# A change to a kernel

A Trainium2 kernel in raw Bass. Each change is traced through the code before it is run; then its result is given, and at the end why.

## The inputs

From the reference program:

~~~python
kernel_name = 'mk_flamingo_gated_d1_seqx_r4_5f5b74'
~~~

The reference program's inputs, by name, type and shape:

~~~text
x: float32 [4, 512, 512]
ctx_2048: float32 [4, 1024, 512]
g_xattn: float32 [1]
g_ffn: float32 [1]
L0_xattn_Wq: float32 [512, 512]
L0_xattn_bq: float32 [512]
L0_xattn_Wkv: float32 [512, 1024]
L0_xattn_bkv: float32 [1024]
L0_xattn_Wp: float32 [512, 512]
L0_xattn_bp: float32 [512]
L0_ffn_w1: float32 [2048, 512]
L0_ffn_b1: float32 [2048]
L0_ffn_ln_g: float32 [2048]
L0_ffn_ln_b: float32 [2048]
L0_ffn_w2: float32 [512, 2048]
L0_ffn_b2: float32 [512]
~~~

## The kernel

This version passes the check below. Parts that the changes do not touch are left out, as marked.

~~~python
from contextlib import ExitStack
import numpy as np
import concourse.bass as bass
from concourse import mybir
F32 = mybir.dt.float32
BF16 = mybir.dt.bfloat16
FP16 = mybir.dt.float16
U16 = mybir.dt.uint16
U8 = mybir.dt.uint8
ALU = mybir.AluOpType
ACT = mybir.ActivationFunctionType
AX_X = mybir.AxisListType.X
RADD = bass.bass_isa.ReduceOp.add
RMAX = bass.bass_isa.ReduceOp.max
P = 128
C = 512
CT = C // P
H = 16
D = C // H
ROWS = 4 * 512
KEYS = 4 * 1024
QT = ROWS // P
KT = KEYS // P
INNER = 2048
IT = INNER // P
EPS = 1e-5
QK_SCALE = float(np.float32(1.0) / np.float32(np.sqrt(D)))
ROUND = 1.5 * 2.0 ** 23
UP16S = 1536.0
LOG255 = float(np.log(255.0))
UNITS = H * QT
WIDTHS = (1536, 1536, 1024)
STARTS = (0, 1536, 3072)
WIDEST = max(WIDTHS)
NCH = len(WIDTHS)
def ds(start, size):
    return bass.ds(start, size)
def after(eng, sem, value):
    if not isinstance(value, int) or value > 0:
        eng.wait_ge(sem, value)
def pipelined(eng, total, unroll, lag, step):
    for g in range(total + lag):
        step(g, g % unroll)
def live(g, total):
    return not isinstance(g, int) or 0 <= g < total
def unit_head(g):
    return g >> 4
def heads(ap):
    return ap.rearrange("p (h d) -> p h d", d=D)
def part(parts, a):
    return parts[:, a * CT:(a + 1) * CT, :].rearrange("p k c -> p (k c)")
def per_head(ap):
    return ap.unsqueeze(2).to_broadcast([P, H, D])
class Core:
    def __init__(self, nc, stack, stage):
        self.nc, self.stack, self.stage = nc, stack, stage
    def sb(self, name, shape, dt):
        return self.stack.enter_context(self.nc.sbuf_tensor(f"{self.stage}_{name}", shape, dt))
    def ps(self, name, shape, dt):
        return self.stack.enter_context(self.nc.psum_tensor(f"{self.stage}_{name}", shape, dt))
    def sem(self, name):
        return self.stack.enter_context(self.nc.semaphore(f"{self.stage}_{name}"))
def keep_alloc(c):
    return {
        "ident32": c.sb("ident32", [P, P], F32),
        "identb": c.sb("identb", [P, P], BF16),
        "ident16": c.sb("ident16", [P, P], FP16),
        "sv": c.sb("sv", [P, C], F32),
        "v_max": c.sb("v_max", [P, C], F32),
        "nsq": c.sb("nsq", [P, UNITS], F32),
        "w_step": c.sb("w_step", [P, 2], F32),
        "w1T": c.sb("w1T", [P, CT, INNER], BF16),
        "w2T": c.sb("w2T", [P, IT, C], BF16),
        "w_scale": c.sb("w_scale", [P, 2], F32),
    }
def project_queries(nc, t, kept, next_loads):
    with ExitStack() as stack:
        c = Core(nc, stack, "q")
        wq = c.sb("wq", [P, CT, C], F32)
        bq = c.sb("bq", [P, C], F32)
        X_BUFS = 4
        x_in = [c.sb(f"x_in{i}", [P, C], F32) for i in range(X_BUFS)]
        inT = [c.sb(f"inT{i}", [P, CT, P], F32) for i in range(2)]
        norm = [c.sb(f"norm{i}", [P, C], F32) for i in range(2)]
        raw = [c.sb(f"raw{i}", [P, C], F32) for i in range(2)]
        scaled = [c.sb(f"scaled{i}", [P, C], F32) for i in range(2)]
        q_int = [c.sb(f"q_int{i}", [P, C], BF16) for i in range(2)]
        q_stage = c.sb("q_stage", [P, H // 4, ROWS], BF16)
        small = c.sb("small", [P, 3, H], F32)
# ... lines 90 to 98 stand in the diff
        total = c.sb("total", [P, 2], F32)
        total_all = c.sb("total_all", [P, 2], F32)
        ps_in = [c.ps(f"ps_in{i}", [P, CT, P], F32) for i in range(2)]
        ps_q = [c.ps(f"ps_q{i}", [P, C], F32) for i in range(2)]
        ps_t = [c.ps(f"ps_t{i}", [P, CT, P], BF16) for i in range(2)]
        q_weights_in = c.sem("q_weights_in")
        x_loaded = [c.sem(f"x_loaded{i}") for i in range(X_BUFS)]
        w_loaded = [c.sem(f"w_loaded{i}") for i in range(2)]
        w_summed = c.sem("w_summed")
        q_stored = c.sem("q_stored")
        last_q_stored = c.sem("last_q_stored")
        const = c.sem("const")
        ident_math = c.sem("ident_math")
        stats_ready = c.sem("stats_ready")
        rstd_ready = c.sem("rstd_ready")
        var_ready = c.sem("var_ready")
        sd_ready = c.sem("sd_ready")
        xn_ready = c.sem("xn_ready")
        x_turned = c.sem("x_turned")
        x_kept = c.sem("x_kept")
        q_ready = c.sem("q_ready")
        q_math = c.sem("q_math")
        qint_ready = c.sem("qint_ready")
        q_turned = c.sem("q_turned")
        q_kept = c.sem("q_kept")
        total_ready = c.sem("total_ready")
        total_all_ready = c.sem("total_all_ready")
        w_math = c.sem("w_math")
        x_tiles = t["x"].rearrange("b (i p) c -> p (b i) c", p=P)
        w_pieces = [t["L0_ffn_w1"].rearrange("(i p) c -> p i c", p=P),
                    t["L0_ffn_w2"].rearrange("o (j c) -> (o j) c", c=C).rearrange("(i p) c -> p i c", p=P)]
        QPER = 6
        def store_queries(eng, i, stored):
            eng.wait_ge(q_kept, (i + 1) * QT // 4)
            part = slice(i * ROWS // 4, (i + 1) * ROWS // 4)
            for g in range(H // 4):
                eng.dma_start(t["q_ints"][4 * g:4 * g + 4, :, part].rearrange("h d r -> (h d) r"),
                              q_stage[:, g, part]).then_inc(stored, 16)
        with nc.Block() as block:
            @block.sync
            def _(sp):
                def load_x(g, s):
                    after(sp, xn_ready, g - X_BUFS + 1)
                    sp.dma_start(x_in[s][:, :], x_tiles[:, ds(g, 1), :]).then_inc(x_loaded[s], 16)
                def load_pieces(g, s):
                    after(sp, w_summed, 2 * (g - 1))
                    for w in range(2):
                        sp.dma_start(w_in[w][s][:, :], w_pieces[w][:, ds(g, 1), :]).then_inc(w_loaded[s], 16)
                load_x(0, 0)
                load_x(1, 1)
                sp.dma_start(wq[:, :, :], t["L0_xattn_Wq"].rearrange("(k p) n -> p k n", p=P)).then_inc(q_weights_in, 16)
                sp.dma_start(bq[:, :], t["L0_xattn_bq"].partition_broadcast(P)).then_inc(q_weights_in, 16)
                load_x(2, 2)
                load_x(3, 3)
                load_pieces(0, 0)
                load_pieces(1, 1)
                for g in range(X_BUFS, QT, X_BUFS):
                    for s in range(X_BUFS):
                        load_x(g + s, s)
                        load_pieces(g + (s - 2), s % 2)
                for g in range(QT - 2, QT):
                    load_pieces(g, g % 2)
                for buffer, source, sem in next_loads:
                    sp.dma_start(buffer, source).then_inc(sem, 16)
                store_queries(sp, 3, last_q_stored)
                sp.wait_ge(q_stored, 16 * 3 * (H // 4))
                sp.wait_ge(last_q_stored, 16 * (H // 4))
            @block.tensor
            def _(pe):
                pe.wait_ge(const, 1)
                pe.wait_ge(q_weights_in, 32)
                def step(g, s):
                    if live(g - 1, QT):
                        r = (s - 1) % 2
                        after(pe, xn_ready, g)
                        after(pe, x_kept, g - 2)
                        for k in range(CT):
                            last = pe.transpose(ps_in[r][:, k, :], norm[r][:, k * P:(k + 1) * P], kept["ident32"][:, :])
                        last.then_inc(x_turned, 1)
                    if live(g - 2, QT):
                        after(pe, x_kept, g - 1)
                        after(pe, q_math, QPER * (g - 4) + 1)
                        for k in range(CT):
                            last = pe.matmul(ps_q[s][:, :], inT[s][:, k, :], wq[:, k, :], start=(k == 0), stop=(k == CT - 1))
                        last.then_inc(q_ready, 1)
                    if live(g - 5, QT):
                        r = (s - 5) % 2
                        after(pe, qint_ready, g - 4)
                        after(pe, q_kept, g - 6)
                        for k in range(CT):
                            last = pe.transpose(ps_t[r][:, k, :], q_int[r][:, k * P:(k + 1) * P], kept["identb"][:, :])
                        last.then_inc(q_turned, 1)
# ... lines 191 to 202 stand in the diff
                    if live(g - 1, QT):
                        r = (s - 1) % 2
                        after(act, x_turned, g)
                        after(act, q_ready, g - 2)
                        act.copy(inT[r][:, :, :], ps_in[r][:, :, :]).then_inc(x_kept, 1)
                    if live(g, QT):
                        for w in range(2):
                            act.activation(w_abs[w][:, :], w_in[w][s][:, :], ACT.Abs,
                                           accum_out=sums[:, w, ds(g, 1)]).then_inc(w_summed, 1)
                    if live(g - 6, QT):
                        after(act, q_turned, g - 5)
                        act.copy(q_stage[:, :, ds((g - 6) * P, P)], ps_t[s][:, 0:CT, :]).then_inc(q_kept, 1)
                pipelined(act, QT, 2, 7, step)
            @block.gpsimd
            def _(pool):
                pool.memset(kept["ident32"][:, :], 0.0).then_inc(ident_math, 1)
                pool.wait_ge(ident_math, 1)
# ... lines 220 to 235 stand in the diff
                    x_now_loaded, loads = x_loaded[s], 4 * (g - s) + 16
                    s = s % 2
                    r = s
                    done = QPER * (g - 4)
                    if live(g - 4, QT):
                        after(dve, q_ready, g - 3)
                        after(dve, q_math, done)
                        dve.tensor_tensor(raw[r][:, :], ps_q[r][:, :], bq[:, :], ALU.add).then_inc(q_math, 1)
                    if live(g, QT):
                        dve.wait_ge(x_now_loaded, loads)
                        after(dve, var_ready, g)
                        after(dve, xn_ready, g - 1)
                        dve.bn_stats(stats[:, :], x_now[:, :]).then_inc(stats_ready, 1)
                    if live(g - 4, QT):
# ... lines 250 to 258 stand in the diff
                        dve.wait_ge(q_math, done + 2)
                        dve.tensor_scalar(small[:, 1, :], small[:, 0, :], QK_SCALE, 1.0 / 127.0, ALU.mult, ALU.mult).then_inc(q_math, 1)
                    if live(g, QT):
                        dve.bn_aggr(mv[:, s, :], stats[:, :]).then_inc(var_ready, 1)
                    if live(g - 4, QT):
                        dve.wait_ge(q_math, done + 3)
                        dve.tensor_scalar(small[:, 1, :], small[:, 1, :], 1e-8, None, ALU.max).then_inc(q_math, 1)
                    if live(g - 1, QT):
                        dve.wait_ge(rstd_ready, g)
                        after(dve, x_turned, g - 2)
                        dve.tensor_scalar(norm[1 - s][:, :], x_last[:, :], mv[:, 1 - s, 0:1], rstd[:, 1 - s:2 - s],
                                          ALU.subtract, ALU.mult).then_inc(xn_ready, 1)
                    if live(g - 4, QT):
                        dve.wait_ge(q_math, done + 4)
                        dve.tensor_copy(sq_tiles[:, :, ds(g - 4, 1)].rearrange("p h a -> p (h a)"), small[:, 1, :])
                        dve.reciprocal(small[:, 2, :], small[:, 1, :]).then_inc(q_math, 1)
                        dve.wait_ge(q_math, done + 5)
                        dve.scalar_tensor_tensor(heads(scaled[r][:, :]), heads(raw[r][:, :]), QK_SCALE, per_head(small[:, 2, :]),
                                                 ALU.mult, ALU.mult).then_inc(q_math, 1)
                        dve.wait_ge(q_math, done + 6)
                        after(dve, q_turned, g - 5)
                        dve.tensor_scalar(q_int[r][:, :], scaled[r][:, :], ROUND, -ROUND, ALU.add, ALU.add).then_inc(qint_ready, 1)
                pipelined(dve, QT, X_BUFS, 7, step)
                dve.wait_ge(qint_ready, QT)
                dve.tensor_scalar(kept["nsq"][:, :], sq[:, :], -1.0, None, ALU.mult)
                dve.wait_ge(w_summed, 2 * QT)
                dve.tensor_reduce(total[:, :], sums[:, :, :], AX_X, ALU.add).then_inc(total_ready, 1)
                dve.wait_ge(total_all_ready, 1)
                dve.tensor_scalar(kept["w_step"][:, :], total_all[:, :], 1.0 / (INNER * C), EPS, ALU.mult, ALU.max).then_inc(w_math, 1)
                dve.wait_ge(w_math, 1)
                dve.reciprocal(kept["w_scale"][:, :], kept["w_step"][:, :])
def tiles_and_pieces(t):
    return (t["ctx_2048"].rearrange("b (i p) c -> p (b i) c", p=P),
            t["L0_ffn_w1"].rearrange("(i p) c -> p i c", p=P),
            t["L0_ffn_w2"].rearrange("(i p) (j c) -> p i j c", p=P, c=C))
def project_keys_values(nc, t, kept, wkv, bkv, weights_in, ctx_in, ctx_loaded, w_in, w_loaded, k_first, q_first):
    with ExitStack() as stack:
        c = Core(nc, stack, "kv")
        BLOCKS = 3 * CT // 2
        inT = [c.sb(f"inT{i}", [P, CT, P], F32) for i in range(2)]
        raw = [c.sb(f"raw{i}", [P, C], F32) for i in range(2)]
        norm = [c.sb(f"norm{i}", [P, C], F32) for i in range(2)]
        kq = [c.sb(f"kq{i}", [P, C], F32) for i in range(2)]
        rest = [c.sb(f"rest{i}", [P, C], F32) for i in range(2)]
        parts = [c.sb(f"parts{i}", [P, 3 * CT, P], BF16) for i in range(2)]
        small = c.sb("small", [P, 3, H], F32)
        v_max = kept["v_max"]
        v_low = c.sb("v_low", [P, C], F32)
        GRP = 8
        v_stage = [c.sb(f"v_stage{i}", [P, H, GRP, D], F32) for i in range(2)]
        k_stage = [c.sb(f"k_stage{i}", [P, 3 * CT, 2 * P], BF16) for i in range(2)]
        tern = [c.sb(f"tern{i}", [P, C], BF16) for i in range(2)]
        ps_in = [c.ps(f"ps_in{i}", [P, CT, P], F32) for i in range(2)]
        ps_k = c.ps("ps_k", [P, C], F32)
        ps_v = c.ps("ps_v", [P, C], F32)
        ps_t = [c.ps(f"ps_t{i}", [P, BLOCKS, P], BF16) for i in range(2)]
        ps_w = [c.ps(f"ps_w{i}", [P, CT, P], BF16) for i in range(2)]
        k_stored = [c.sem(f"k_stored{i}") for i in range(2)]
        v_stored = [c.sem(f"v_stored{i}") for i in range(2)]
        ctx_turned = c.sem("ctx_turned")
        ctx_kept = c.sem("ctx_kept")
        k_ready = c.sem("k_ready")
        v_ready = c.sem("v_ready")
        kv_math = c.sem("kv_math")
        hi_ready = c.sem("hi_ready")
        rest_ready = c.sem("rest_ready")
        mid_ready = c.sem("mid_ready")
        parts_ready = c.sem("parts_ready")
        parts_turned = c.sem("parts_turned")
        parts_kept = c.sem("parts_kept")
        w_math = c.sem("w_math")
        tern_ready = c.sem("tern_ready")
        w_turned = c.sem("w_turned")
        w_kept = c.sem("w_kept")
        v_math = c.sem("v_math")
        v_biased = c.sem("v_biased")
        q_loaded = c.sem("q_loaded")
        ctx_tiles, w1_pieces, w2_pieces = tiles_and_pieces(t)
        UNROLL = 8
        NPER = 9
        K_STORES, V_STORES = 4, 4
        with nc.Block() as block:
            @block.sync
            def _(sp):
                def step(g, s):
                    if live(g, KT) and live(g - 2, KT):
                        after(sp, ctx_turned, g - 1)
                        sp.dma_start(ctx_in[s % 2][:, :], ctx_tiles[:, ds(g, 1), :]).then_inc(ctx_loaded[s % 2], 16)
                        piece = w2_pieces[:, ds((g - s) >> 3, 1), s // 2, :] if s % 2 else w1_pieces[:, ds(g >> 1, 1), :]
                        after(sp, tern_ready, g - 1)
                        sp.dma_start(w_in[s % 2][:, :], piece).then_inc(w_loaded[s % 2], 16)
                    i, j = (g - 3) // GRP - 1, (g - 3) % GRP
                    if 0 <= i < KT // GRP - 1 and j < V_STORES:
                        store_values(i, j)
                    if g == KT + 3:
                        for j in range(V_STORES):
                            store_values(KT // GRP - 1, j)
                    if s % 2 and live(g - 4, KT):
                        cols, slot = ds((g - 5) * P, 2 * P), (s - 4) % 4 // 2
                        after(sp, parts_kept, 2 * (g - 3))
                        for a in range(3):
                            sp.dma_start(k_first[a * D:(a + 1) * D, cols],
                                         k_stage[slot][0:D, a * CT, :]).then_inc(k_stored[slot], 16)
                        sp.dma_start(t["k_parts"][:, :, cols].rearrange("n p r -> p n r"),
                                     k_stage[slot][:, :, :]).then_inc(k_stored[slot], 16)
# ... lines 364 to 370 left out
                for g in range(KT + 6):
                    step(g, g % UNROLL)
# ... lines 373 to 377 left out
            def _(pe):
                pe.wait_ge(weights_in, 32)
                def step(g, s):
                    if live(g, KT):
                        pe.wait_ge(ctx_loaded[s % 2], 8 * (g - s % 2) + 16)
                        after(pe, ctx_kept, g - 1)
                        for k in range(CT):
                            last = pe.transpose(ps_in[s % 2][:, k, :], ctx_in[s % 2][:, k * P:(k + 1) * P], kept["ident32"][:, :])
                        last.then_inc(ctx_turned, 1)
                    if live(g - 2, KT):
                        after(pe, tern_ready, g - 1)
                        after(pe, w_kept, g - 3)
                        for k in range(CT):
                            last = pe.transpose(ps_w[s % 2][:, k, :], tern[s % 2][:, k * P:(k + 1) * P], kept["identb"][:, :])
                        last.then_inc(w_turned, 1)
                    if live(g - 1, KT):
                        r = (s - 1) % 2
                        after(pe, ctx_kept, g)
                        after(pe, v_biased, g - 1)
                        for k in range(CT):
                            last = pe.matmul(ps_v[:, :], inT[r][:, k, :], wkv[:, k, C:2 * C], start=(k == 0), stop=(k == CT - 1))
                        last.then_inc(v_ready, 1)
                        after(pe, kv_math, NPER * (g - 2) + 3 if live(g - 2, KT) else 0)
                        for k in range(CT):
                            last = pe.matmul(ps_k[:, :], inT[r][:, k, :], wkv[:, k, 0:C], start=(k == 0), stop=(k == CT - 1))
                        last.then_inc(k_ready, 1)
                    if live(g - 3, KT):
                        r = (s - 3) % 2
                        after(pe, parts_ready, g - 2)
                        for half in range(2):
                            after(pe, parts_kept, 2 * (g - 4) + half + 1 if live(g - 4, KT) else 0)
                            for n in range(BLOCKS):
                                last = pe.transpose(ps_t[half][:, n, :], parts[r][:, half * BLOCKS + n, :], kept["identb"][:, :])
                            last.then_inc(parts_turned, 1)
                for g in range(KT + 5):
                    step(g, g % UNROLL)
            @block.scalar
            def _(act):
                def step(g, s):
                    if live(g, KT):
                        after(act, ctx_turned, g + 1)
                        after(act, k_ready, g - 1)
                        act.copy(inT[s % 2][:, :, :], ps_in[s % 2][:, :, :]).then_inc(ctx_kept, 1)
                    if live(g - 4, KT):
                        r = (s - 4) % 4
                        if r % 2 == 0 and live(g - 8, KT):
                            after(act, k_stored[r // 2], K_STORES * (4 * (g - r) - 16))
                        for half in range(2):
                            after(act, parts_turned, 2 * (g - 4) + half + 1)
                            act.copy(k_stage[r // 2][:, half * BLOCKS:(half + 1) * BLOCKS, (r % 2) * P:(r % 2 + 1) * P],
                                     ps_t[half][:, :, :]).then_inc(parts_kept, 1)
                    if live(g - 2, KT):
                        r = (s - 2) % UNROLL
                        after(act, w_turned, g - 1)
                        if r % 2:
                            act.copy(kept["w2T"][:, r // 2 * CT:(r // 2 + 1) * CT, ds((g - 2 - r) * (P // UNROLL), P)],
                                     ps_w[s % 2][:, :, :]).then_inc(w_kept, 1)
                        else:
                            act.copy(kept["w1T"][:, :, ds((g - 2) * (P // 2), P)], ps_w[s % 2][:, :, :]).then_inc(w_kept, 1)
                    if live(g - 2, KT):
                        r = (s - 2) % 2
                        after(act, kv_math, NPER * (g - 1))
                        after(act, parts_turned, 2 * (g - 3) if live(g - 3, KT) else 0)
                        act.copy(part(parts[r], 0), kq[r][:, :]).then_inc(hi_ready, 1)
                        after(act, rest_ready, g - 1)
                        act.copy(part(parts[r], 1), rest[r][:, :]).then_inc(mid_ready, 1)
                for g in range(KT + 5):
                    step(g, g % UNROLL)
            @block.gpsimd
            def _(pool):
                def step(g, s):
                    if live(g - 2, KT):
                        r = (s - 2) % 2
                        after(pool, hi_ready, g - 1)
                        after(pool, parts_ready, g - 3)
                        pool.tensor_tensor(rest[r][:, :], kq[r][:, :], part(parts[r], 0), ALU.subtract).then_inc(rest_ready, 1)
                        after(pool, mid_ready, g - 1)
                        pool.tensor_tensor(part(parts[r], 2), rest[r][:, :], part(parts[r], 1), ALU.subtract).then_inc(parts_ready, 1)
                for g in range(KT + 5):
                    step(g, g % UNROLL)
            @block.vector
            def _(dve):
# ... lines 460 to 463 left out
                def step(g, s):
                    if live(g - 1, KT):
# ... lines 466 to 468 left out
                        dve.tensor_scalar(w_in[r][:, :], w_in[r][:, :], scale, ROUND, ALU.mult, ALU.add).then_inc(w_math, 1)
# ... lines 470 to 476 left out
                        dve.tensor_tensor(v_tile, heads(ps_v[:, :]), heads(bkv[:, C:2 * C]), ALU.add).then_inc(v_biased, 1)
                        dve.wait_ge(w_math, 2 * g - 1)
                        dve.tensor_scalar(w_in[r][:, :], w_in[r][:, :], -ROUND, -1.0, ALU.add, ALU.max).then_inc(w_math, 1)
                        dve.wait_ge(v_biased, g)
                        dve.tensor_tensor(heads(v_max[:, :]), v_tile, heads(v_max[:, :]), ALU.max).then_inc(kv_math, 1)
                        dve.scalar_tensor_tensor(heads(v_low[:, :]), v_tile, -1.0, heads(v_low[:, :]), ALU.mult, ALU.max).then_inc(kv_math, 1)
# ... lines 483 to 489 left out
                        dve.tensor_tensor(raw[r][:, :], ps_k[:, :], bkv[:, 0:C], ALU.add).then_inc(kv_math, 1)
# ... lines 491 to 494 left out
                        dve.tensor_scalar(small[:, 1, :], small[:, 0, :], 1.0 / 127.0, 1e-8, ALU.mult, ALU.max).then_inc(kv_math, 1)
                        dve.wait_ge(kv_math, done + 5)
                        dve.reciprocal(small[:, 2, :], small[:, 1, :]).then_inc(kv_math, 1)
                        dve.wait_ge(kv_math, done + 6)
                        dve.tensor_tensor(heads(norm[r][:, :]), heads(raw[r][:, :]), per_head(small[:, 2, :]), ALU.mult).then_inc(kv_math, 1)
                        dve.wait_ge(kv_math, done + 7)
                        dve.tensor_scalar(norm[r][:, :], norm[r][:, :], ROUND, -ROUND, ALU.add, ALU.add).then_inc(kv_math, 1)
                        dve.wait_ge(kv_math, done + 8)
                        after(dve, parts_ready, g - 2)
                        dve.tensor_tensor(heads(kq[r][:, :]), heads(norm[r][:, :]), per_head(small[:, 1, :]), ALU.mult).then_inc(kv_math, 1)
                for g in range(KT + 5):
                    step(g, g % UNROLL)
def attend(nc, t, kept, o_sum, den, k_first, q_first):
    with ExitStack() as stack:
# ... lines 509 to 554 left out
        with nc.Block() as block:
# ... lines 556 to 587 left out
            def _(pe):
# ... lines 589 to 591 left out
                def step(g, s):
                    slot, at = s // QT, (s % QT) * P
                    r = (s - V_LAG) % UNROLL
                    if live(g, UNITS) and s % QT == 0:
                        after(pe, kq_loaded[slot], ((g >> 5) + slot) * KQ_LOADS)
                    for j in range(NCH):
                        if live(g, UNITS):
                            buffer = scores[(s * NCH + j) % 2]
                            after(pe, scaled_ready, g * NCH + (j - 1))
                            for x in range(0, WIDTHS[j], 512):
                                last = pe.matmul(buffer[:, x:x + 512], q_head[slot][:, at:at + P],
                                                 k_head[slot][:, STARTS[j] + x:STARTS[j] + x + 512], start=True, stop=True)
                            last.then_inc(scores_ready, 1)
                        if j == 0 and live(g - V_LAG, UNITS):
                            after(pe, o_kept, g - V_LAG - 1)
                            keep_clock(ps_o[r % 2], slot, at, 3)
                        if j == 1 and live(g - V_LAG, UNITS):
                            if r % QT == 0:
                                pe.wait_ge(v_ready, unit_head(g - V_LAG) + 1)
                            pe.wait_ge(probs_ready, (g - V_LAG) * PIECES + PIECES)
                            for k in range(KT):
                                last = pe.matmul(ps_o[r % 2][:, 0:D], probsT[r % C_BUFS][:, k, :],
                                                 v_head[r // QT][:, k * D:(k + 1) * D], start=(k == 0), stop=(k == KT - 1))
                            last.then_inc(pv_ready, 1)
                        if j == 2 and live(g - V_LAG, UNITS):
                            after(pe, o_kept, g - V_LAG)
                            keep_clock(ps_o[(r + 1) % 2], slot, at, 3)
                pipelined(pe, UNITS, UNROLL, V_LAG, step)
            @block.vector
            def _(dve):
                for g in range(UNITS):
                    u = g % S_BUFS
                    after(dve, pairs_ready, g - S_BUFS + 1)
                    for j in range(NCH):
                        dve.wait_ge(scores_ready, g * NCH + (j + 1))
                        dve.tensor_scalar(scaled[u][:, STARTS[j]:STARTS[j] + WIDTHS[j]], scores[(g * NCH + j) % 2][:, 0:WIDTHS[j]],
                                          kept["nsq"][:, g:g + 1], None, ALU.mult, ALU.min,
                                          accum_out=low[u][:, j:j + 1]).then_inc(scaled_ready, 1)
                    if g == V_FIRST - 1:
                        dve.wait_ge(v_max_all, 1)
                        dve.tensor_scalar(kept["sv"][:, :], v_top[:, :], 1.0 / 127.0, 1e-8, ALU.mult, ALU.max).then_inc(sv_ready, 1)
                        dve.wait_ge(sv_ready, 1)
                        dve.reciprocal(v_inv[:, :], kept["sv"][:, :]).then_inc(inv_ready, 1)
            @block.gpsimd
            def _(pool):
                def lowest(g):
# ... lines 638 to 643 left out
                    pool.tensor_scalar(bias_row[:, u:u + 1], low_row[:, :], 1.0, LOG255, ALU.mult, ALU.add).then_inc(row_ready, 1)
# ... lines 645 to 652 left out
                def scale_values(h):
# ... lines 654 to 656 left out
                    pool.tensor_tensor(raw, raw, v_inv[:, h * D:(h + 1) * D].unsqueeze(1).to_broadcast([P, KT, D]),
                                       ALU.mult).then_inc(v_scaled, 1)
# ... lines 659 to 669 left out
            def _(act):
                def quantise_values(h):
                    act.wait_ge(v_scaled, h + 1)
                    act.activation(v_raw[:, :], v_raw[:, :], ACT.Copy, bias=ROUND).then_inc(v_upped, 1)
                    act.wait_ge(v_upped, h + 1)
                    after(act, pv_ready, (h - 1) * QT)
                    act.activation(v_head[h % 2][:, :], v_raw[:, :], ACT.Copy, bias=-ROUND).then_inc(v_ready, 1)
                for g in range(UNITS + O_LAG):
# ... lines 678 to 686 left out
                    if live(g, UNITS):
# ... lines 688 to 691 left out
                        act.activation(pairs[g % R_BUFS][:, :].bitcast(U8).rearrange("p (c two) -> p two c", two=2),
                                       scaled[u][:, :].rearrange("p (two c) -> p two c", two=2), ACT.Exp,
                                       bias=bias_row[:, u:u + 1], scale=-1.0, accum_out=den[:, g:g + 1]).then_inc(pairs_ready, 1)
def mix(nc, t, kept, o_sum, den, ints_T, step_1, next_loads):
    with ExitStack() as stack:
# ... lines 697 to 716 left out
        sd = c.sb("sd", [P, GRP], F32)
# ... lines 718 to 722 left out
        const = c.sem("const")
# ... lines 724 to 736 left out
        sd_ready = c.sem("sd_ready")
# ... lines 738 to 744 left out
        with nc.Block() as block:
# ... lines 746 to 761 left out
            def _(pool):
                pool.wait_ge(p_step_ready, 2)
                steps = p_step[:, 1, :].rearrange("p (h i) -> p h i", i=QT)
                def step(g, s):
                    if live(g, QT):
                        after(pool, out_ready, g - 1)
                        pool.tensor_tensor(heads(scaled[s % 2][:, :]), heads(o_sum[:, ds(g * C, C)]),
                                           steps[:, :, ds(g, 1)].to_broadcast([P, H, D]), ALU.mult).then_inc(scaled_ready, 1)
                        pool.wait_ge(scaled_ready, g + 1)
                        after(pool, out_turned, g - 1)
                        pool.tensor_tensor(out[s % 2][:, :], scaled[s % 2][:, :], kept["sv"][:, :], ALU.mult).then_inc(out_ready, 1)
                pipelined(pool, QT, GRP, GRP, step)
            @block.tensor
            def _(pe):
                pe.wait_ge(loaded, 48)
                def step(g, s):
                    if live(g, QT):
                        after(pe, out_kept, g - 1)
                        pe.wait_ge(out_ready, g + 1)
                        for k in range(CT):
                            last = pe.transpose(ps_in[s % 2][:, k, :], out[s % 2][:, k * P:(k + 1) * P], kept["ident32"][:, :])
                        last.then_inc(out_turned, 1)
                    if live(g - 1, QT):
                        r = (s - 1) % 2
                        after(pe, biased_ready, g - 2)
                        after(pe, out_kept, g)
                        for k in range(CT):
                            last = pe.matmul(ps_p[r][:, :], outT[r][:, k, :], wp[:, k, :], start=(k == 0), stop=(k == CT - 1))
                        last.then_inc(proj_ready, 1)
                    if live(g - N_LAG, QT):
                        after(pe, ints_kept, g - N_LAG - 1)
                        after(pe, upped_ready, g - N_LAG + 1)
                        for k in range(CT):
                            last = pe.transpose(ps_n[s % 2][:, k, :], upped[(s - N_LAG) % GRP][:, k * P:(k + 1) * P], kept["ident16"][:, :])
                        last.then_inc(ints_turned, 1)
                pipelined(pe, QT, GRP, N_LAG, step)
            @block.scalar
            def _(act):
                act.wait_ge(loaded, 48)
                act.activation(gate_tanh[:, :], gate[:, :], ACT.Tanh).then_inc(gate_ready, 1)
                act.wait_ge(const, 1)
                def step(g, s):
                    if live(g, QT):
                        after(act, proj_ready, g - 1)
                        after(act, out_turned, g + 1)
                        act.copy(outT[s % 2][:, :, :], ps_in[s % 2][:, :, :]).then_inc(out_kept, 1)
                    if live(g - N_LAG, QT):
                        after(act, ints_turned, g - N_LAG + 1)
                        act.activation(ints_T[:, :, ds((g - N_LAG) * P, P)], ps_n[s % 2][:, :, :], ACT.Copy,
                                       bias=-UP16S).then_inc(ints_kept, 1)
                    if live(g - 1, QT):
                        i = (s - 1) % GRP
                        act.wait_ge(centred_ready, g)
                        after(act, dev_ready, g - 2)
                        act.activation(squares[i % 2][:, :], centred[i][:, :], ACT.Square, accum_out=dev[:, i:i + 1]).then_inc(dev_ready, 1)
                    if s == 0 and live(g - 1, QT):
                        act.wait_ge(dev_ready, g)
                        act.activation(sd[:, :], dev[:, :], ACT.Sqrt, bias=eps_sq[:, 0:1], scale=(1.0 + EPS) / C).then_inc(sd_ready, 1)
                pipelined(act, QT, GRP, N_LAG, step)
            @block.vector
            def _(dve):
                dve.memset(eps_sq[:, :], EPS * EPS).then_inc(const, 1)
                dve.reciprocal(p_step[:, 0, :], den[:, :]).then_inc(p_step_ready, 1)
# ... lines 825 to 827 left out
                def step(g, s):
                    if live(g, QT):
# ... lines 830 to 832 left out
                        dve.tensor_tensor(biased[s % 2][:, :], ps_p[s % 2][:, :], bp[:, :], ALU.add).then_inc(biased_ready, 1)
                        dve.wait_ge(x_loaded[s], 4 * (g - s) + 16)
                        dve.wait_ge(biased_ready, g + 1)
                        dve.scalar_tensor_tensor(x1, biased[s % 2][:, :], gate_tanh[:, 0:1], x_in[s][:, :],
                                                 ALU.mult, ALU.add, accum_out=row_sum[:, s:s + 1]).then_inc(x_ready, 1)
                        dve.wait_ge(x_ready, g + 1)
                        after(dve, centred_ready, g - GRP + 1)
                        dve.tensor_scalar(mean[:, s:s + 1], row_sum[:, s:s + 1], 1.0 / C, None, ALU.mult).then_inc(mean_ready, 1)
# ... lines 841 to 846 left out
                    if s == GRP - 1 and live(g, QT):
                        group = g >> 2
                        done = group * RPER
                        dve.wait_ge(sd_ready, group + 1)
                        dve.reciprocal(row[:, 1, :], sd[:, :]).then_inc(row_math, 1)
                        dve.wait_ge(row_math, done + 1)
                        dve.wait_ge(max_ready, g + 1)
                        dve.tensor_tensor(row[:, 2, :], row[:, 1, :], row[:, 0, :], ALU.mult).then_inc(row_math, 1)
                        dve.wait_ge(row_math, done + 2)
                        dve.tensor_scalar(row[:, 3, :], row[:, 2, :], 1e-5, 1.0 / 127.0, ALU.max, ALU.mult).then_inc(row_math, 1)
                        dve.wait_ge(row_math, done + 3)
                        dve.tensor_scalar(step_1[:, ds(g - s, GRP)], row[:, 3, :], kept["w_step"][:, 0:1], None, ALU.mult)
                        dve.reciprocal(row[:, 4, :], row[:, 3, :]).then_inc(row_math, 1)
                        dve.wait_ge(row_math, done + 4)
                        dve.tensor_tensor(row[:, 5, :], row[:, 1, :], row[:, 4, :], ALU.mult).then_inc(row_math, 1)
                        dve.wait_ge(row_math, done + 5)
                        for i in range(GRP):
                            after(dve, ints_turned, g - 2 * GRP + 2 + i)
                            dve.tensor_scalar(upped[i][:, :], centred[i][:, :], row[:, 5, i:i + 1], UP16S,
                                              ALU.mult, ALU.add).then_inc(upped_ready, 1)
                pipelined(dve, QT, GRP, GRP, step)
def feed_forward(nc, t, kept, x1, ints_T, step_1, rows, loaded):
    with ExitStack() as stack:
# ... lines 870 to 875 left out
        eps = c.sb("eps", [P, 1], F32)
# ... lines 877 to 886 left out
        sd = c.sb("sd", [P, GRP], F32)
        rstd = c.sb("rstd", [P, GRP], F32)
# ... lines 889 to 897 left out
        const = c.sem("const")
# ... lines 899 to 905 left out
        sd_ready = c.sem("sd_ready")
        rstd_ready = c.sem("rstd_ready")
# ... lines 908 to 924 left out
        with nc.Block() as block:
# ... lines 926 to 986 left out
            def _(act):
                act.wait_ge(loaded, 80)
                act.activation(gate_tanh[:, :], gate[:, :], ACT.Tanh).then_inc(gate_ready, 1)
                act.wait_ge(const, 2)
                def round_(G, _):
                    if live(G - 1, NG):
                        act.wait_ge(dev_ready, G * GRP)
                        act.activation(sd[:, :], dev[:, :], ACT.Sqrt, bias=eps[:, 0:1], scale=1.0 / INNER).then_inc(sd_ready, 1)
                    if live(G - 2, NG):
                        act.wait_ge(y_sq_ready, (G - 1) * GRP)
                        act.activation(rms[:, :], y_sq[:, :], ACT.Sqrt, bias=eps[:, 0:1], scale=1.0 / INNER).then_inc(rms_ready, 1)
                    if live(G - 1, NG):
                        for i in range(GRP):
                            act.wait_ge(shift_ready, G)
                            after(act, upped_ready, (G - 2) * GRP + (i + 1))
                            act.activation(act_out[i][:, :], pre[i][:, :], ACT.Identity, bias=shift[:, i:i + 1],
                                           scale=rstd[:, i:i + 1]).then_inc(norm_ready, 1)
                    if live(G, NG):
# ... lines 1005 to 1011 left out
                        for i in range(GRP):
                            after(act, dev_ready, first + i)
                            act.wait_ge(mean_ready, first + i + 1)
                            act.activation(squares[:, :], pre[i][:, :], ACT.Square, bias=mean_neg[:, i:i + 1],
# ... lines 1016 to 1025 left out
            def _(pool):
                pool.memset(inv_n[:, :], -1.0 / INNER).then_inc(const, 1)
                pool.wait_ge(const, 2)
                pool.wait_ge(loaded, 80)
                def round_(G, _):
                    if live(G - 1, NG):
                        pool.wait_ge(mean_ready, G * GRP)
                        pool.wait_ge(rstd_ready, G)
                        pool.tensor_tensor(shift[:, :], mean_neg[:, :], rstd[:, :], ALU.mult).then_inc(shift_ready, 1)
                        for i in range(GRP):
                            pool.wait_ge(norm_ready, (G - 1) * GRP + (i + 1))
                            pool.tensor_tensor(act_out[i][:, :], act_out[i][:, :], ln_g[:, :], ALU.mult).then_inc(gain_ready, 1)
                    if live(G, NG):
                        for i in range(GRP):
                            pool.wait_ge(gelu_ready, G * GRP + (i + 1))
                            pool.tensor_tensor(mean_neg[:, i:i + 1], h_sum[:, i:i + 1], inv_n[:, i:i + 1], ALU.mult).then_inc(mean_ready, 1)
                pipelined(pool, NG, 1, 3, round_)
            @block.vector
            def _(dve):
                dve.memset(eps[:, :], EPS).then_inc(const, 1)
                dve.wait_ge(loaded, 80)
                dve.wait_ge(gate_ready, 1)
                def round_(G, _):
                    if live(G - 1, NG):
                        dve.wait_ge(sd_ready, G)
                        dve.reciprocal(rstd[:, :], sd[:, :]).then_inc(rstd_ready, 1)
                    if live(G - 2, NG):
# ... lines 1053 to 1055 left out
                        dve.reciprocal(row[:, 0, :], rms[:, :]).then_inc(row_math, 1)
                        dve.wait_ge(y_max_ready, first + GRP)
                        dve.wait_ge(row_math, done + 1)
                        dve.tensor_tensor(row[:, 1, :], row[:, 0, :], y_max[:, :], ALU.mult).then_inc(row_math, 1)
                        dve.wait_ge(row_math, done + 2)
                        dve.tensor_scalar(row[:, 2, :], row[:, 1, :], 1e-5, 1.0 / 127.0, ALU.max, ALU.mult).then_inc(row_math, 1)
                        dve.wait_ge(row_math, done + 3)
                        dve.reciprocal(row[:, 3, :], row[:, 2, :]).then_inc(row_math, 1)
                        dve.tensor_scalar(step_2[:, :], row[:, 2, :], kept["w_step"][:, 1:2], None, ALU.mult).then_inc(row_math, 1)
                        dve.wait_ge(row_math, done + 5)
                        dve.tensor_tensor(row[:, 4, :], row[:, 0, :], row[:, 3, :], ALU.mult).then_inc(row_math, 2)
                        dve.wait_ge(row_math, done + 7)
                    def quantise(i):
                        if live(G - 2, NG):
                            tile = (G - 2) * GRP + i
                            after(dve, ints_turned, 2 * (tile - 1))
                            dve.tensor_scalar(upped[i % 2][:, :], act_out[i][:, :], row[:, 4, i:i + 1], UP16S,
                                              ALU.mult, ALU.add).then_inc(upped_ready, 1)
                    def keep(i):
                        if live(G - 2, NG):
                            tile = (G - 2) * GRP + i
                            after(dve, out_ready, tile - GRP + 1)
                            for half in range(2):
                                dve.wait_ge(ints_turned, 2 * tile + 1 + half)
                                dve.tensor_scalar(intsT2[i][:, half * (IT // 2):(half + 1) * (IT // 2), :], ps_t[half][:, :, :],
                                                  -UP16S, None, ALU.add).then_inc(ints_kept, 1)
                    def first_product(i):
                        if live(G, NG):
# ... lines 1084 to 1086 left out
                            for j in range(NB):
                                dve.wait_ge(h_ready, tile * NB + (j + 1))
                                dve.scalar_tensor_tensor(pre[i][:, j * C:(j + 1) * C], ps_h[j][:, :], step_1[:, ds(at, 1)],
                                                         b1[:, j * C:(j + 1) * C], ALU.mult, ALU.add).then_inc(pre_ready, 1)
                    def offset(i):
                        if live(G - 1, NG):
                            tile = (G - 1) * GRP + i
                            dve.wait_ge(gain_ready, tile + 1)
                            dve.tensor_tensor(act_out[i][:, :], act_out[i][:, :], ln_b[:, :], ALU.add).then_inc(y_ready, 1)
# ... lines 1096 to 1098 left out
                    def second_product(i):
                        if live(G - 2, NG):
# ... lines 1101 to 1103 left out
                            dve.scalar_tensor_tensor(biased[:, :], ps_o[i % 2][:, :], step_2[:, i:i + 1], b2[:, :],
                                                     ALU.mult, ALU.add).then_inc(biased_ready, 1)
                            dve.wait_ge(biased_ready, tile + 1)
                            dve.scalar_tensor_tensor(x1[:, ds(tile * C, C)], biased[:, :], gate_tanh[:, 0:1], x1[:, ds(tile * C, C)],
                                                     ALU.mult, ALU.add).then_inc(result_ready, 1)
# ... lines 1109 to 1191 left out
~~~

## The check

Each version is built for the chip and then run in the instruction-level simulator with its race detector on. The run must end, and the outputs must be finite and agree with the reference within bounds. A version can fail by a data race, a semaphore race, a deadlock, NaN or inf, wrong values, a read of memory that it has not written, or a refusal by the build. The simulator fills memory that was never written with NaN and refuses most reads of bytes that still belong to an earlier tile.

## Change 1, to the kernel above

~~~diff
--- before.py
+++ after.py
@@ -90,9 +90,9 @@
         sq = c.sb("sq", [P, UNITS], F32)
         stats = c.sb("stats", [P, 6], F32)
         mv = c.sb("mv", [P, 2, 2], F32)
-        sd = c.sb("sd", [P, 2], F32)
         rstd = c.sb("rstd", [P, 2], F32)
-        eps = c.sb("eps", [P, 1], F32)
+        var = c.sb("var", [P, 2], F32)
+        power = c.sb("power", [P, 1], F32)
         w_in = [[c.sb(f"w{w}_in{i}", [P, C], F32) for i in range(2)] for w in (1, 2)]
         w_abs = [c.sb(f"w_abs{i}", [P, C], BF16) for i in range(2)]
         sums = c.sb("sums", [P, 2, QT], F32)
@@ -191,12 +191,7 @@
                 pipelined(pe, QT, 2, 7, step)
             @block.scalar
             def _(act):
-                act.wait_ge(const, 2)
-                def step(g, s):
-                    if live(g, QT):
-                        after(act, var_ready, g + 1)
-                        after(act, xn_ready, g - 1)
-                        act.activation(sd[:, s:s + 1], mv[:, s, 1:2], ACT.Sqrt, bias=eps[:, 0:1]).then_inc(sd_ready, 1)
+                def step(g, s):
                     if live(g, QT):
                         act.wait_ge(w_loaded[s], 16 * (g - s) + 32)
                         after(act, w_summed, 2 * g)
@@ -220,16 +215,22 @@
                 pool.affine_select(out=kept["ident32"][:, :], in_=kept["ident32"][:, :], compare_op=ALU.not_equal,
                                    fill=1.0, base=0, pattern=[[-1, P]], channel_multiplier=1).then_inc(ident_math, 1)
                 pool.wait_ge(ident_math, 2)
+                pool.memset(power[:, :], -0.5)
                 pool.tensor_copy(kept["identb"][:, :], kept["ident32"][:, :])
                 pool.tensor_copy(kept["ident16"][:, :], kept["ident32"][:, :]).then_inc(const, 1)
-                for i in range(3):
-                    store_queries(pool, i, q_stored)
+                for g in range(QT):
+                    s = g % 2
+                    pool.wait_ge(var_ready, g + 1)
+                    after(pool, xn_ready, g - 1)
+                    pool.tensor_scalar(var[:, s:s + 1], mv[:, s, 1:2], 1.0, EPS, ALU.mult, ALU.add).then_inc(sd_ready, 1)
+                    pool.wait_ge(sd_ready, g + 1)
+                    pool.tensor_tensor(rstd[:, s:s + 1], var[:, s:s + 1], power[:, 0:1], ALU.pow).then_inc(rstd_ready, 1)
+                    if g in (7, 11, 15):
+                        store_queries(pool, (g - 7) // 4, q_stored)
                 pool.wait_ge(total_ready, 1)
                 pool.partition_all_reduce(total_all[:, :], total[:, :], P, RADD).then_inc(total_all_ready, 1)
             @block.vector
             def _(dve):
-                dve.wait_ge(const, 1)
-                dve.memset(eps[:, :], EPS).then_inc(const, 1)
                 sq_tiles = sq[:, :].rearrange("p (h i) -> p h i", i=QT)
                 def step(g, s):
                     x_now, x_last = x_in[s], x_in[(s - 1) % X_BUFS]
@@ -250,9 +251,6 @@
                         dve.wait_ge(q_math, done + 1)
                         dve.tensor_reduce(small[:, 0, :], heads(raw[r][:, :]), AX_X, ALU.max,
                                           apply_absolute_value=True).then_inc(q_math, 1)
-                    if live(g - 1, QT):
-                        after(dve, sd_ready, g)
-                        dve.reciprocal(rstd[:, 1 - s:2 - s], sd[:, 1 - s:2 - s]).then_inc(rstd_ready, 1)
                     if live(g, QT):
                         dve.wait_ge(stats_ready, g + 1)
                     if live(g - 4, QT):
~~~

### Trace

1. The hunks, in order.
- Allocation: `sd` [P,2] and `eps` [P,1] go; `var` [P,2] and `power` [P,1] come, all F32. The bytes are equal, so space is unchanged.
- Scalar: `act.wait_ge(const, 2)` and the Sqrt block go, with the waits `var_ready >= g+1` and `xn_ready >= g-1` and the `sd_ready` increment.
- GpSimd: `power` memset; a 16-trip loop computing `var` and `rstd`, incrementing `sd_ready` and `rstd_ready`; `store_queries` for i = 0, 1, 2 moves inside the loop at g = 7, 11, 15.
- Vector start: the `const` wait and the `eps` memset with its increment go.
- Vector step: the reciprocal with its `sd_ready` wait and `rstd_ready` increment goes.

2. Names and counts. `const` now receives one increment, from the `ident16` copy. The printed waiter in this stage is `pe.wait_ge(const, 1)`, which one increment meets. The scalar wait for 2 is removed. `sd_ready` and `rstd_ready` each have GpSimd as their only incrementer, 16 times each. The stage's printed lines read neither `sd` nor `eps` any more.

3. Is `power` written before the pow reads it? `pool.memset(power[:, :], -0.5)` has no increment of its own. The first pow follows `pool.wait_ge(sd_ready, 1)`, met by the later GpSimd `tensor_scalar`. Each Q7 core takes its instructions in FIFO order and touches only its own 16 partitions, and that `tensor_scalar` completes on all cores before the wait passes. Both operands are [P,1] in SBUF, so the memset has finished on every core. The value is ordered.

4. Is the formula right? `var = mv*1.0 + EPS`, then `var ** -0.5`, which equals the old 1/sqrt(var + EPS). `var[:, s:s+1]` is read after `sd_ready >= g+1`, so the dependence between the two instructions is guarded. All operands are SBUF F32, which GpSimd can reach. The Trainium skill does not say whether GpSimd takes a pow in `tensor_tensor`; that stays a small build risk.

5. Reuse of `rstd` and `mv`. At g = 2 GpSimd waits `xn_ready >= 1`, so the norm of tile 0 has read `rstd[0]` before it is rewritten. That norm itself waited `rstd_ready >= 1`, so the pow had read `var[0]`. Vector at g = 2 waits `xn_ready >= 1` before `bn_stats`, and `bn_aggr` into `mv[:, 0, :]` follows it, so GpSimd's read of `mv` slot 0 is over. The norm of tile g-1 reads column 1-s, the column written for that tile's parity. No race appears here.

6. Does moving the stores into the loop form a cycle? `store_queries` begins with `eng.wait_ge(q_kept, (i + 1) * QT // 4)`. QT = 2048/128 = 16, so i = 0, 1, 2 wait for 4, 8, 12. GpSimd reaches i = 0 after finishing trip g = 7, when `rstd_ready` is 8. It issues trip 8 only once `q_kept >= 4`.

7. Which scalar step brings `q_kept` to 4? The copy to `q_stage` runs under `live(g - 6, QT)`. Step 6 gives 1, step 7 gives 2, step 8 gives 3, step 9 gives 4. Earlier in the same step 9, `live(8, 16)` holds and the engine issues `after(act, x_turned, g)`, a wait for `x_turned >= 9`. The `q_kept` copy stands after it on the scalar queue, so it cannot start first.

8. Who brings `x_turned` to 9? The tensor engine's first block runs under `live(g - 1, QT)`: step 1 gives 1, step 9 gives 9. In step 9 it waits `after(pe, xn_ready, g)`, that is 9.

9. Who brings `xn_ready` to 9? Vector's norm runs under `live(g - 1, QT)`, first in step 1. Step 9 supplies the ninth increment, after `dve.wait_ge(rstd_ready, g)` with g = 9. GpSimd supplies `rstd_ready` 9 in its trip g = 8, by `var`, the `sd_ready` wait and the pow.

10. The chain closes. GpSimd after trip 7 waits `q_kept` 4; scalar step 9 waits `x_turned` 9; tensor step 9 waits `xn_ready` 9; vector step 9 waits `rstd_ready` 9; GpSimd must pass its `q_kept` wait to supply it. Could the earlier values all be reached? Trip 7 needs `var_ready` 8 and `xn_ready` 6. Vector step 7 gives `var_ready` 8, and step 6 gives `xn_ready` 6; both need `rstd_ready` of at most 7. So GpSimd does reach the blocking wait.

11. Could something else raise `q_kept`? The only printed increment is the scalar `q_stage` copy, and the lines standing in the diff hold no other. In the previous code the Sqrt and reciprocal sat on scalar and vector, so GpSimd's store wait held nobody's `rstd`. That independence is what the move removes.

12. The remaining store points. g = 11 waits `q_kept` 8, which comes at scalar step 13 and needs `x_turned` 13 and so `rstd_ready` 13, while only 12 have been given; the same cycle would form. At g = 15 all 16 values have been given, so the wait for 12 would be harmless. The later `total_ready` wait is after the loop and would also be harmless.

13. Weighing. Races on `power`, `var`, `rstd` and `mv` are closed by the waits in steps 3 and 5. The pow operand carries a slight chance of a build refusal. The cycle in step 10 depends on program order and counts alone, so it holds on every schedule. The forecast is a hang in the query stage, with `q_kept` stuck at 3 and `rstd_ready` at 8.

Verdict before the run: it deadlocks (chance of passing: 2 in 100).

### Result

The version deadlocked.

~~~text
DeadlockException: Deadlock detected!
simulate(): machine quiescent with 5 timeline(s) still parked — deadlock:
  Core 0: DVE waits for PL, PL waits for ACT, ACT waits for PE, PE waits for DVE.
  Core 0: DVE is stuck at I-849 (EventSemaphore, just before kernel.py:267): q_rstd_ready (Sem118) is 8 and must be >= 9. PL I-628 (TensorTensor, kernel.py:227) would add 1, but comes 6 instructions after I-620, where PL is stuck; 7 more instructions would add to it.
  Core 0: PL is stuck at I-620 (DMACopy, kernel.py:135): q_q_kept (Sem128) is 3 and must be >= 4. ACT I-500 (TensorCopy, kernel.py:209) would add 1, but comes 4 instructions after I-495, where ACT is stuck; 12 more instructions would add to it.
  Core 0: ACT is stuck at I-495 (EventSemaphore, just before kernel.py:202): q_x_turned (Sem122) is 8 and must be >= 9. PE I-258 (Matmult, kernel.py:176) would add 1, but comes 4 instructions after I-254, where PE is stuck; 7 more instructions would add to it.
  Core 0: PE is stuck at I-254 (EventSemaphore, just before kernel.py:176): q_xn_ready (Sem121) is 8 and must be >= 9. DVE I-850 (TensorScalarPtr, kernel.py:267) would add 1, but comes 1 instruction after I-849, where DVE is stuck; 7 more instructions would add to it.
  Core 0: SP is stuck at I-103 (DMACopy, kernel.py:142): q_xn_ready (Sem121) is 8 and must be >= 9. DVE I-850 (TensorScalarPtr, kernel.py:267) would add 1, but comes 1 instruction after I-849, where DVE is stuck; 7 more instructions would add to it.
~~~

## Trying a fix

Step 10 of the trace found this cycle: PL holds at `q_kept` 3 of 4 while DVE needs `rstd_ready` 9. Step 12 found its repeat at g = 11. Each store needs one more trip first, so i = 0 and 1 move to g = 8 and 12.

~~~diff
--- before.py
+++ after.py
@@ -226,5 +226,5 @@
                     pool.wait_ge(sd_ready, g + 1)
                     pool.tensor_tensor(rstd[:, s:s + 1], var[:, s:s + 1], power[:, 0:1], ALU.pow).then_inc(rstd_ready, 1)
-                    if g in (7, 11, 15):
+                    if g in (8, 12, 15):
                         store_queries(pool, (g - 7) // 4, q_stored)
                 pool.wait_ge(total_ready, 1)
~~~

Trips 8 and 12 supply `rstd_ready` 9 and 13 before the waits for `q_kept` 4 and 8, which scalar steps 9 and 13 meet. All 16 values precede the wait for 12. The index `(g - 7) // 4` still gives 0, 1, 2, so `q_stored` reaches its full count. Space is unchanged. What remains is a fault later than trip 7, or values moved across a rounding edge by the pow; both look unlikely. Chance of passing: 93 in 100.

The patched version passed the check.

The run confirms that both cycles are gone and that the counts, races and values hold in the simulator; the patched version was not run on a chip. It cures the fault, and GpSimd keeps the new `rstd` work. "Each store needs one more trip first" is false for i = 2: at g = 15 all 16 values were already given. Given up is slack: `rstd_ready` 10 and 14 still wait for `q_kept` 4 and 8.

## Why change 1 failed

Queues issue in order, so a wait on one queue must not need an increment that stands behind it on the same queue. The rule comes from the code. Before the change scalar and vector made `rstd`, so GpSimd's store wait held back no norm.

These are real semaphore waits. The Trainium skill's page on debugging hangs names unsatisfiable semaphore waits as a cause, so a chip would hang too (not run).

The trace in hindsight. The forecast of the trace was right. Steps 6 to 10 decided it, and they hold. Step 12's second cycle, at g = 11, recounts correctly: `q_kept` 8 needs `rstd_ready` 13 with 12 given. The failing run stopped before it, and the patched version lacks it. Step 12 also holds for g = 15, where the store stayed and the run passed. The doubt in step 4 about `ALU.pow` on GpSimd is settled for the build and the simulator, since the patched version keeps the line and passes; that says nothing of a chip. The order of `power` in step 3 was not contradicted. No step needed the left-out lines.

To carry over. When per-tile work moves onto a queue that also waits for a later pipeline stage, compute how many of that queue's own new increments each such wait needs before it can be met, and check that they all precede it.
